# Second convolution: the unit border copies move from the Vector engine to the Scalar engine, with the split, low-part and table hand-offs between engines rearranged

A Trainium2 kernel in raw Bass, reviewed for correctness before it was run.

## The reference

~~~python
import numpy as np
import jax
import jax.numpy as jnp
def _softmax(x, axis=-1):
    return jax.nn.softmax(x, axis=axis)
def _gelu(x):
    return jax.nn.gelu(x, approximate=True)
def _silu(x):
    return jax.nn.silu(x)
def _sigmoid(x):
    return jax.nn.sigmoid(x)
def _layernorm(x, axis=-1, eps=1e-5):
    m = jnp.mean(x, axis=axis, keepdims=True)
    v = jnp.var(x, axis=axis, keepdims=True)
    return (x - m) / jnp.sqrt(v + eps)
def _scatter_add(tgt, idx, src, axis=0):
    return tgt.at[idx].add(src)
def _segment_sum(src, seg, n):
    return jax.ops.segment_sum(src, seg, n)
kernel_name = 'mk_conv_preact_d2_conv_nchw8_758457'
def setup_inputs(seed: int = 0):
    np.random.seed(seed)
    _w = jnp.asarray
    def _rec_inputs():
        import jax
        import jax.numpy as jnp
        _gk = jax.random.key(seed)
        x = 1.508e-05 + 1 * jax.random.normal(jax.random.fold_in(_gk, 1), (8, 8, 1024, 1024), jnp.float32)
        return x
    x = _rec_inputs()
    def _L0_conv_setup():
        import jax, jax.numpy as jnp
        from jax import lax
        import numpy as np
        K = 13
        SIGMA = 6.0
        C = 8
        PAD = K // 2
        def _scipy_gaussian_kernel_2d(kernel_size: int, sigma: float) -> np.ndarray:
            radius = int(4.0 * sigma + 0.5)
            x = np.arange(-radius, radius + 1, dtype=np.float64)
            g1d = np.exp(-0.5 / (sigma * sigma) * x * x)
            g1d /= g1d.sum()
            delta = np.zeros(kernel_size, dtype=np.float64)
            delta[kernel_size // 2] = 1.0
            padded = np.pad(delta, radius, mode='symmetric')
            k1d = np.convolve(padded, g1d, mode='valid')
            k2d = np.outer(k1d, k1d)
            return k2d.astype(np.float32)
        key = jax.random.key(seed)
        x = jax.random.normal(key, (8, C, 1024, 1024), dtype=jnp.float32)
        k2d = _scipy_gaussian_kernel_2d(K, SIGMA)
        w = jnp.tile(jnp.asarray(k2d)[None, None], (C, 1, 1, 1))
        return {'x': x, 'w': w}
    _L0_conv_all = _L0_conv_setup()
    _L0_conv_in = {k: v for k, v in _L0_conv_all.items() if k in ('w', )}
    del _L0_conv_all
    def _L1_conv_setup():
        import jax, jax.numpy as jnp
        import numpy as np
        from jax import lax
        TEMPERATURE = 1.0
        def binarize(w, temperature=TEMPERATURE):
            replace = jnp.clip(w, -1.0, 1.0)
            mean = jnp.mean(jnp.abs(w), axis=(-1, -2, -3), keepdims=True)
            binary = jnp.sign(jnp.clip(w / max(temperature, 0.0), -1.0, 1.0))
            return (lax.stop_gradient(binary - replace) + replace) * mean
        key = jax.random.key(seed)
        k1, k2, k3 = jax.random.split(key, 3)
        x = jax.random.normal(k1, (16, 8, 1024, 1024), dtype=jnp.float32)
        weight = jax.random.normal(k2, (8, 8, 3, 3), dtype=jnp.float32)
        bias = jax.random.normal(k3, (8,), dtype=jnp.float32)
        return {'x': x, 'weight': weight, 'bias': bias}
    _L1_conv_all = _L1_conv_setup()
    _L1_conv_in = {k: v for k, v in _L1_conv_all.items() if k in ('weight', 'bias', )}
    del _L1_conv_all
    return {
        "x": x,
        "L0_conv_w": _L0_conv_in["w"],
        "L1_conv_weight": _L1_conv_in["weight"],
        "L1_conv_bias": _L1_conv_in["bias"],
    }
def reference(x, L0_conv_w, L1_conv_weight, L1_conv_bias):
    import jax
    import jax.numpy as jnp
    def _L0_conv_ref(x, w):
        import jax, jax.numpy as jnp
        from jax import lax
        import numpy as np
        K = 13
        SIGMA = 6.0
        C = 8
        PAD = K // 2
        def _scipy_gaussian_kernel_2d(kernel_size: int, sigma: float) -> np.ndarray:
            radius = int(4.0 * sigma + 0.5)
            x = np.arange(-radius, radius + 1, dtype=np.float64)
            g1d = np.exp(-0.5 / (sigma * sigma) * x * x)
            g1d /= g1d.sum()
            delta = np.zeros(kernel_size, dtype=np.float64)
            delta[kernel_size // 2] = 1.0
            padded = np.pad(delta, radius, mode='symmetric')
            k1d = np.convolve(padded, g1d, mode='valid')
            k2d = np.outer(k1d, k1d)
            return k2d.astype(np.float32)
        xp = jnp.pad(x, ((0, 0), (0, 0), (PAD, PAD), (PAD, PAD)), mode='reflect')
        out = lax.conv_general_dilated(xp, w, window_strides=(1, 1), padding='VALID', dimension_numbers=('NCHW', 'OIHW', 'NCHW'), feature_group_count=C)
        return out
    def _L1_conv_ref(x, weight, bias):
        import jax, jax.numpy as jnp
        import numpy as np
        from jax import lax
        TEMPERATURE = 1.0
        def binarize(w, temperature=TEMPERATURE):
            replace = jnp.clip(w, -1.0, 1.0)
            mean = jnp.mean(jnp.abs(w), axis=(-1, -2, -3), keepdims=True)
            binary = jnp.sign(jnp.clip(w / max(temperature, 0.0), -1.0, 1.0))
            return (lax.stop_gradient(binary - replace) + replace) * mean
        w = binarize(weight)
        xp = jnp.pad(x, ((0, 0), (0, 0), (1, 1), (1, 1)), mode='edge')
        out = lax.conv_general_dilated(xp, w, window_strides=(1, 1), padding='VALID', lhs_dilation=(1, 1), rhs_dilation=(1, 1), dimension_numbers=('NCHW', 'OIHW', 'NCHW'), feature_group_count=1)
        return out + bias[None, :, None, None]
    def _gn(v, G=4, eps=1e-5):
        B_, C_, H_, W_ = v.shape
        g = v.reshape(B_, G, C_ // G, H_, W_)
        m = jnp.mean(g, axis=(2, 3, 4), keepdims=True)
        s = jnp.var(g, axis=(2, 3, 4), keepdims=True)
        return ((g - m) / jnp.sqrt(s + eps)).reshape(v.shape)
    def _ln_c(v, eps=1e-6):
        m = jnp.mean(v, axis=1, keepdims=True)
        s = jnp.var(v, axis=1, keepdims=True)
        return (v - m) / jnp.sqrt(s + eps)
    def _ln_t(v, eps=1e-5):
        m = jnp.mean(v, axis=-1, keepdims=True)
        s = jnp.var(v, axis=-1, keepdims=True)
        return (v - m) / jnp.sqrt(s + eps)
    def _to_tokens(v):
        B_, C_, H_, W_ = v.shape
        return v.reshape(B_, C_, H_ * W_).transpose(0, 2, 1)
    def _from_tokens(t, like):
        B_, C_, H_, W_ = like.shape
        return t.transpose(0, 2, 1).reshape(B_, C_, H_, W_)
    x = x + _L0_conv_ref(_gn(x), L0_conv_w)
    x = x + _L1_conv_ref(_gn(x), L1_conv_weight, L1_conv_bias)
    return x
_drawn_inputs = setup_inputs
def setup_inputs(seed=0):
    import zlib
    import numpy as np
    out = dict(_drawn_inputs(seed))
    spreads = {}
    factors = {'L0_conv_w': 24.349}
    for name, (base, spread) in spreads.items():
        noise = np.random.default_rng([zlib.crc32(name.encode()), seed]).standard_normal(out[name].shape)
        drawn = base * np.exp(spread * noise) if base else spread * noise
        out[name] = jnp.asarray(drawn.astype(out[name].dtype))
    for name, factor in factors.items():
        out[name] = (out[name] * factor).astype(out[name].dtype)
    return out
~~~

## The kernel before

This version passed the check below.

~~~python
B, C, H, W = 8, 8, 1024, 1024
NCH = B * C
GROUP_CH = 2
NG = NCH // GROUP_CH
GPB = C // GROUP_CH
P = 128
K0, PAD0 = 13, 6
RB, CB = 16, 8
A_OUT, J_OUT = H // RB, W // CB
A_IN, J_IN = A_OUT + 1, J_OUT + 2
CH = CB // 2
R_SIDE = RB + K0 - 1
P_SIDE = R_SIDE * CH
P_HALF = RB * CH
NBLK = 2 * 2 + 1
XCOLS = A_IN * J_IN
EDGE = (H * W - (A_IN - 2) * RB * (J_IN - 3) * CB) // P
NCHUNK = 5
CH_A = A_IN // NCHUNK
TILES = 4
A_T = A_OUT // TILES
GSCALE = 16.0
WSCALE = 1024.0
EPS = 1e-5
WIN, STEP = 16, 14
NWIN = -(-H // STEP)
RPB = NWIN * STEP
UNITS = B * NWIN // 2
UPB = NWIN // 2
Q_ROWS = B * RPB + 2
UN = 8
def build(nc, xb, edge, band, w0, centre, bias0, band1, w1, bias1, gmask, y1, y2):
    from contextlib import ExitStack
    import concourse.bass as bass
    from concourse import mybir
    F32, F16 = mybir.dt.float32, mybir.dt.float16
    ALU, ACT, AX = mybir.AluOpType, mybir.ActivationFunctionType, mybir.AxisListType
    RADD = bass.bass_isa.ReduceOp.add
    ds = bass.ds
    CREDIT = 1
    with ExitStack() as ctx:
        def sb(name, shape, dt=F32):
            return ctx.enter_context(nc.sbuf_tensor(name, shape, dt))
        def sem(name):
            return ctx.enter_context(nc.semaphore(name))
        psum = [ctx.enter_context(nc.psum_tensor(f"acc{s}", [P, 4, 512], F32)) for s in range(2)]
        xs = [sb(f"x{s}", [P, XCOLS]) for s in range(4)]
        CHUNK, BANDC = CH_A * J_IN, NBLK * P
        work = sb("work", [P, 2 * CHUNK + 2 * BANDC])
        nrm = [work[:, s * CHUNK:(s + 1) * CHUNK] for s in range(2)]
        bandf = [work[:, 2 * CHUNK + s * BANDC:2 * CHUNK + (s + 1) * BANDC] for s in range(2)]
        yst = [sb(f"y1_{s}", [P, 2048]) for s in range(2)]
        edge_buf = sb("edge_buf", [P, 2 * GROUP_CH * EDGE])
        edges = [edge_buf[:, s * GROUP_CH * EDGE:(s + 1) * GROUP_CH * EDGE] for s in range(2)]
        wtmp = sb("wtmp", [P, NBLK * P])
        whi = [sb(f"whi{s}", [P, NBLK * P], F16) for s in range(4)]
        wlo = [sb(f"wlo{s}", [P, NBLK * P], F16) for s in range(4)]
        ctr = sb("ctr", [P, NBLK * P])
        side = [sb(f"side{s}", [P, A_T, 2 * J_IN], F16) for s in range(2)]
        wmax = sb("wmax", [P, C])
        w0s = xs[3][:, 0:C * K0 * K0].rearrange("p (c k) -> p c k", c=C)
        zero = xs[2][:, 0:640]
        ystat = sb("ystat", [P, 2 * NCH])
        bias_c = sb("bias_c", [P, NCH])
        NBN = 16
        xbn = sb("xbn", [P, (2 * NBN + 1) * 6])
        ybn = sb("ybn", [P, 2 * TILES * 4 * 6])
        mv = sb("mv", [P, 2])
        pool_gate, dve_gate = sb("pool_gate", [P, 4]), sb("dve_gate", [P, 1])
        ymv = sb("ymv", [P, 2])
        credit = sb("credit", [P, 24])
        msum = sb("msum", [P, 1])
        vpart = sb("vpart", [P, 1])
        vsum = sb("vsum", [P, 1])
        dev = sb("dev", [P, 1])
        var = sb("var", [P, 1])
        root = sb("root", [P, 1])
        rroot = sb("rroot", [P, 1])
        twice = sb("twice", [P, 1])
        rsig = sb("rsig", [P, 1])
        sigma = sb("sigma", [P, 1])
        total = sb("total", [P, 1])
        rtot = sb("rtot", [P, 1])
        mean = sb("mean", [P, 1])
        gain = [sb(f"gain{s}", [P, 1]) for s in range(2)]
        shift = [sb(f"shift{s}", [P, 1]) for s in range(2)]
        unscale = [sb(f"unscale{s}", [P, 1]) for s in range(4)]
        level = [sb(f"level{s}", [P, 1]) for s in range(4)]
        PIECES = 4
        piece_rows = [0] + [A_IN - 16 * (PIECES - 1 - n) for n in range(PIECES)]
        piece_loaded = [[sem(f"piece_loaded{c}_{n}") for n in range(PIECES)] for c in range(GROUP_CH)]
        x_loaded = [sem(f"x_loaded{s}") for s in range(4)]
        edge_loaded = [sem(f"edge_loaded{s}") for s in range(2)]
        band_loaded = [sem(f"band_loaded{s}") for s in range(2)]
        const_loaded = sem("const_loaded")
        zero_ready = sem("zero_ready")
        zero_stored = sem("zero_stored")
        wmax_ready = sem("wmax_ready")
        dve_step = sem("dve_step")
        part_mean_ready = sem("part_mean_ready")
        mean_summed = sem("mean_summed")
        part_var_ready = sem("part_var_ready")
        var_summed = sem("var_summed")
        var_ready = sem("var_ready")
        root_ready = sem("root_ready")
        gain_ready = sem("gain_ready")
        band_read = sem("band_read")
        weights_ready = sem("weights_ready")
        norm_ready = sem("norm_ready")
        hi_ready = sem("hi_ready")
        whi_ready = sem("whi_ready")
        split_ready = sem("split_ready")
        side_ready = sem("side_ready")
        tile_done = sem("tile_done")
        evac_done = [sem(f"evac_done{s}") for s in range(2)]
        ystat_done = [sem(f"ystat_done{s}") for s in range(2)]
        yaggr_done = sem("yaggr_done")
        ystat_kept = sem("ystat_kept")
        y_stored = [sem(f"y_stored{s}") for s in range(2)]
        xv = [x[:].rearrange("p (a j) -> p a j", a=A_IN) for x in xs]
        parts = [v.bitcast(F16) for v in xv]
        hiv = [v[:, :, 0:J_IN] for v in parts]
        lov = [v[:, :, J_IN:2 * J_IN] for v in parts]
        UC = 2 * W
        JP = J_OUT + 2
        yin = [xs[2 * (s // 4)][:, (s % 4) * UC:(s % 4 + 1) * UC] for s in range(UN)]
        u_nrm = [work[:, s * UC:(s + 1) * UC] for s in range(2)]
        u_parts = [xs[1][:, s * 2 * CB * JP:(s + 1) * 2 * CB * JP].bitcast(F16)
                   .rearrange("p (w h c j) -> p w h c j", w=2, h=2, c=CB) for s in range(4)]
        yout = [xs[3][:, s * UC:(s + 1) * UC] for s in range(4)]
        NB1 = 3 * P
        SETUP0 = C * K0 * K0
        b1f, pos, neg = [xs[3][:, SETUP0 + n * NB1:SETUP0 + (n + 1) * NB1] for n in range(3)]
        sign = sb("sign", [P, NB1], F16)
        w1s = sb("w1s", [P, C * 9])
        wabs = sb("wabs", [P, 1])
        oscale = sb("oscale", [P, 1])
        bias_p = sb("bias_p", [P, 1])
        mask = sb("mask", [P, NG])
        ones = sb("ones", [P, UPB])
        gain_u, shift_u = sb("gain_u", [P, UNITS]), sb("shift_u", [P, UNITS])
        mean_b, shift_b, gain_b = sb("mean_b", [P, B]), sb("shift_b", [P, B]), sb("gain_b", [P, B])
        pm, cm, dv, dv2, pv, cv = [edge_buf[:, n * NCH:(n + 1) * NCH] for n in range(6)]
        gm, gms, vr, rt, rrt, tw, tw2, rs, sel, sel2, gv = [
            edge_buf[:, 6 * NCH + n * NG:6 * NCH + (n + 1) * NG] for n in range(11)]
        yin_loaded = [sem(f"yin_loaded{s}") for s in range(UN)]
        u_step = sem("u_step")
        signs_ready = sem("signs_ready")
        pm_ready, cm_ready, pv_ready, cv_ready = sem("pm_ready"), sem("cm_ready"), sem("pv_ready"), sem("cv_ready")
        vr_ready, rt_ready, tables_ready = sem("vr_ready"), sem("rt_ready"), sem("tables_ready")
        u_norm_ready, u_hi_ready, u_lo_ready = sem("u_norm_ready"), sem("u_hi_ready"), sem("u_lo_ready")
        u_split_ready = sem("u_split_ready")
        u_conv_done = sem("u_conv_done")
        added = [sem(f"added{s}") for s in range(UN)]
        stored = [sem(f"stored{s}") for s in range(4)]
        SPLIT_CREDIT = 2
        EARLY = B - 1
        PASSES = UNITS // UN
        def added_before(v, back, i):
            return added[(v - back) % UN], CREDIT + i + 1 + (v - back) // UN
        CHUNKS = {4: range(0, 3), 5: range(3, 5), 6: range(5, 8), 7: range(8, 10)}
        FIRST_STEP = {2: 1, 3: 9}
        PREP_STEPS = 9 + 3 * GROUP_CH
        block = ctx.enter_context(nc.Block())
        @block.sync
        def _(sp):
            def load_group(G, gi, first=False):
                for c in range(GROUP_CH):
                    k, s = GROUP_CH * G + c, (GROUP_CH * gi + c) % 4
                    if not first:
                        sp.wait_ge(tile_done, TILES * (k - 3))
                    sp.dma_start(xs[s][:], xb[ds(k, 1), :, :].rearrange("k p e -> p (k e)")).then_inc(x_loaded[s], 16)
                sp.dma_start(edges[gi % 2], edge[ds(G, 1), :, :].rearrange("g p e -> p (g e)")).then_inc(edge_loaded[gi % 2], 16)
            def load_bands(G, gi, first=False):
                for c in range(GROUP_CH):
                    if not first:
                        sp.wait_ge(band_read, GROUP_CH * (G - 1) + c + 1)
                    sp.dma_start(bandf[c], band[(GROUP_CH * gi + c) % C]).then_inc(band_loaded[c], 16)
            def load_pieces(c):
                for n in range(PIECES):
                    cols = slice(piece_rows[n] * J_IN, piece_rows[n + 1] * J_IN)
                    sp.dma_start(xs[c][:, cols], xb[c, :, cols]).then_inc(piece_loaded[c][n], 16)
            load_pieces(0)
            sp.dma_start(w0s, w0.partition_broadcast(P)).then_inc(const_loaded, 16)
            sp.dma_start(ctr[:], centre).then_inc(const_loaded, 16)
            for dst, src in ((bias_c[:], bias0), (b1f, band1), (w1s[:], w1), (bias_p[:], bias1), (mask[:], gmask)):
                sp.dma_start(dst, src).then_inc(const_loaded, 16)
            load_bands(0, 0, first=True)
            sp.dma_start(edges[0], edge[0]).then_inc(edge_loaded[0], 16)
            load_pieces(1)
            sp.wait_ge(zero_ready, 1)
            for b in range(B):
                rows = y1[:, b * RPB + H + 2:(b + 1) * RPB, :].rearrange("c q w -> c (q w)").rearrange("c (s w) -> c s w", s=16)
                sp.dma_start(rows, zero[:, 0:rows.shape[2]]).then_inc(zero_stored, 16)
            rows = y1[:, B * RPB:B * RPB + 2, :].rearrange("c q w -> c (q w)").rearrange("c (s w) -> c s w", s=16)
            sp.dma_start(rows, zero[:, 0:rows.shape[2]]).then_inc(zero_stored, 16)
            sp.wait_ge(zero_stored, 16 * (B + 1))
            sp.wait_ge(signs_ready, 1)
            load_group(1, 1, first=True)
            def load_unit(u, s):
                for w in range(2):
                    q = STEP * (2 * u + w)
                    sp.dma_start(yin[s][:, w * W:(w + 1) * W],
                                 y1[:, ds(q, WIN), :].rearrange("c q w -> q c w")).then_inc(yin_loaded[s], 16)
            def step(b, gi, has_band, has_x):
                g = GPB * b + gi
                if isinstance(g, int) and g == NG - 1:
                    sp.wait_ge(tile_done, TILES * (NCH - 2))
                    for s in range(2):
                        sp.wait_ge(y_stored[s], CREDIT + 48 * C * EARLY)
                    for u in range(4):
                        load_unit(u, u)
                if has_band:
                    load_bands(g + 1, gi + 1)
                for t in range(2 * TILES):
                    c, tc, s = t // TILES, t % TILES, t % 2
                    ch = GROUP_CH * gi + c
                    q = RPB * b + 1 + RB * A_T * tc
                    sp.wait_ge(evac_done[s], CREDIT + 4 * g + t // 2 + 1)
                    rows = y1[ch:ch + 1, ds(q, RB * A_T), :].rearrange("k (a r) w -> (k r) a w", r=RB)
                    rows = rows.rearrange("r a (c j) -> r c a j", c=CB)
                    rows = rows.rearrange("r c a j -> (r c) a j")
                    sp.dma_start(rows, yst[s][:].rearrange("p (a j) -> p a j", a=A_T)).then_inc(y_stored[s], 16)
                    if tc == 0:
                        sp.dma_start(y1[ch, ds(q - 1, 1), :].rearrange("q (c j) -> (q c) j", c=CB),
                                     yst[s][0:CB, 0:J_OUT]).then_inc(y_stored[s], 16)
                    if tc == TILES - 1:
                        sp.dma_start(y1[ch, ds(q + RB * A_T, 1), :].rearrange("q (c j) -> (q c) j", c=CB),
                                     yst[s][P - CB:P, 2048 - J_OUT:2048]).then_inc(y_stored[s], 16)
                if has_x:
                    load_group(g + 2, gi + 2)
            with sp.Fori(0, B - 1) as b:
                for gi in range(GPB):
                    step(b, gi, True, True)
            for gi in range(GPB):
                step(B - 1, gi, gi < 3, gi < 2)
            for s in range(2):
                sp.wait_ge(y_stored[s], CREDIT + 48 * NCH)
            LEAD = 6
            for u in range(4, LEAD):
                load_unit(u, u)
            def unit_step(i, last):
                for v in range(UN):
                    u = UN * i + v
                    if not last or v + LEAD < UN:
                        sp.wait_ge(*added_before(v, UN - LEAD, i))
                        load_unit(u + LEAD, (v + LEAD) % UN)
                    sp.wait_ge(*added_before(v, 0, i))
                    q = 2 * STEP * u
                    sp.dma_start(y2[ds(q, 2 * STEP), :, :].rearrange("(w r) c e -> (r c) w e", w=2),
                                 yout[v % 4][C:P - C, :].rearrange("p (w e) -> p w e", w=2)).then_inc(stored[v % 4], 16)
            with sp.Fori(0, PASSES - 1) as i:
                unit_step(i, False)
            unit_step(PASSES - 1, True)
            for s in range(4):
                sp.wait_ge(stored[s], CREDIT + 16 * UNITS // 4)
        @block.gpsimd
        def _(pool):
            nc.gpsimd.memset(zero, 0.0).then_inc(zero_ready, 1)
            nc.gpsimd.memset(pool_gate[:], 0.0).then_inc(zero_ready, 1)
            pool.wait_ge(zero_ready, 2)
            with pool.Fori(0, NG) as g:
                pool.wait_ge(part_mean_ready, g + 1)
                nc.gpsimd.tensor_tensor(pool_gate[:, 0:1], pool_gate[:, 1:2], pool_gate[:, 2:3], ALU.add)
                nc.gpsimd.partition_all_reduce(msum[:], mv[:, 0:1], P, RADD).then_inc(mean_summed, 1)
                pool.wait_ge(part_var_ready, g + 1)
                nc.gpsimd.tensor_tensor(pool_gate[:, 0:1], pool_gate[:, 1:2], pool_gate[:, 2:3], ALU.add)
                nc.gpsimd.partition_all_reduce(vsum[:], vpart[:], P, RADD).then_inc(var_summed, 1)
            for n, (b0, b1) in enumerate(((0, EARLY), (EARLY, B))):
                cols = slice(b0 * C, b1 * C)
                pool.wait_ge(pm_ready, n + 1)
                nc.gpsimd.partition_all_reduce(cm[:, cols], pm[:, cols], P, RADD).then_inc(cm_ready, 1)
                pool.wait_ge(pv_ready, n + 1)
                nc.gpsimd.partition_all_reduce(cv[:, cols], pv[:, cols], P, RADD).then_inc(cv_ready, 1)
        @block.tensor
        def _(pe):
            with pe.Fori(0, NCH // 4) as i:
                for s in range(4):
                    k = 4 * i + s
                    pe.wait_ge(weights_ready, k + 1)
                    for t in range(TILES):
                        n = TILES * s + t
                        chunks = -(-(A_T * (t + 1) + 1) // CH_A)
                        pe.wait_ge(split_ready, NCHUNK * k + chunks)
                        pe.wait_ge(evac_done[n % 2], CREDIT + 8 * i + n // 2)
                        for blk in range(NBLK):
                            if blk == NBLK - 1:
                                pe.wait_ge(side_ready, 16 * i + n + 1)
                            for wt, part in ((whi, 0), (whi, 1), (wlo, 0)):
                                for bank in range(4):
                                    if blk < NBLK - 1:
                                        a, j = A_T * t + 4 * bank + blk // 2, blk % 2
                                        src = (hiv, lov)[part][s][:, a:a + 4, j:j + J_OUT]
                                        wts = wt[s][:, blk * P:(blk + 1) * P]
                                    else:
                                        j = part * J_IN + 2
                                        src = side[n % 2][0:P_SIDE, 4 * bank:4 * bank + 4, j:j + J_OUT]
                                        wts = wt[s][0:P_SIDE, blk * P:(blk + 1) * P]
                                    mm = nc.tensor.matmul(psum[n % 2][:, bank, :], wts, src,
                                                          start=(blk == 0 and wt is whi and part == 0),
                                                          stop=(blk == NBLK - 1 and wt is wlo))
                        mm.then_inc(tile_done, 1)
            pe.wait_ge(signs_ready, 1)
            for s in range(2):
                pe.wait_ge(evac_done[s], CREDIT + 2 * NCH)
            with pe.Fori(0, PASSES) as i:
                for v in range(UN):
                    pe.wait_ge(u_split_ready, SPLIT_CREDIT + UN * i + v + 1)
                    pe.wait_ge(*added_before(v, 2, i))
                    for tap in (1, 0, 2):
                        wt = sign[:, tap * P:(tap + 1) * P]
                        for win in range(2):
                            for half in range(2):
                                out = psum[v % 2][:, 2 * win + half, :]
                                for part in range(2):
                                    src = u_parts[v % 4][:, win, part]
                                    lo, hi = 4 * half, 4 * half + 4
                                    first, last = tap == 1 and part == 0, tap == 2 and part == 1
                                    if tap == 0 and half == 0:
                                        nc.tensor.matmul(out[:, J_OUT:], wt, src[:, 0:3, 1:1 + J_OUT],
                                                         start=False, stop=False)
                                        mm = nc.tensor.matmul(out[:, 0:J_OUT], wt, src[:, CB - 1, 0:J_OUT],
                                                              start=False, stop=False)
                                    elif tap == 2 and half == 1:
                                        nc.tensor.matmul(out[:, 0:3 * J_OUT], wt, src[:, 5:8, 1:1 + J_OUT],
                                                         start=False, stop=False)
                                        mm = nc.tensor.matmul(out[:, 3 * J_OUT:], wt, src[:, 0, 2:2 + J_OUT],
                                                              start=False, stop=last)
                                    else:
                                        mm = nc.tensor.matmul(out, wt, src[:, lo + tap - 1:hi + tap - 1, 1:1 + J_OUT],
                                                              start=first, stop=last)
                    mm.then_inc(u_conv_done, 1)
        @block.scalar
        def _(act):
            def take_root(G):
                act.wait_ge(var_ready, G + 1)
                nc.scalar.activation(root[:], var[:], ACT.Sqrt).then_inc(root_ready, 1)
            def normalise(G, gi, j):
                s, q = (GROUP_CH * gi + j // NCHUNK) % 4, j % NCHUNK
                if j == 0:
                    act.wait_ge(gain_ready, G + 1)
                if not (isinstance(G, int) and G == 0 and j < 2):
                    act.wait_ge(split_ready, 2 * NCHUNK * G + j - 1)
                src = xs[s][:, q * CH_A * J_IN:(q + 1) * CH_A * J_IN]
                nc.scalar.activation(nrm[j % 2], src, ACT.Identity, bias=shift[gi % 2][:],
                                     scale=gain[gi % 2][:]).then_inc(norm_ready, 1)
                act.wait_ge(norm_ready, 2 * NCHUNK * G + j + 1)
                nc.scalar.activation(hiv[s][:, q * CH_A:(q + 1) * CH_A, :],
                                     nrm[j % 2].rearrange("p (a j) -> p a j", a=CH_A), ACT.Identity).then_inc(hi_ready, 1)
            def evacuate(g, gi, t):
                c, tc, s = t // TILES, t % TILES, t % 2
                k = GROUP_CH * g + c
                act.wait_ge(tile_done, 8 * g + t + 1)
                act.wait_ge(ystat_done[s], CREDIT + 4 * g + t // 2)
                act.wait_ge(y_stored[s], CREDIT + 48 * k + (0, 0, 32, 16)[tc])
                nc.scalar.activation(yst[s][:], psum[s][:].rearrange("p b e -> p (b e)"), ACT.Identity,
                                     bias=level[(GROUP_CH * gi + c) % 4][:], scale=unscale[(GROUP_CH * gi + c) % 4][:]).then_inc(evac_done[s], 1)
            take_root(0)
            for j in range(2 * NCHUNK):
                normalise(0, 0, j)
            def table_root(n, b0, b1):
                act.wait_ge(vr_ready, n + 1)
                cols = slice(b0 * GPB, b1 * GPB)
                nc.scalar.activation(rt[:, cols], vr[:, cols], ACT.Sqrt).then_inc(rt_ready, 1)
            def split_unit(i, v):
                u = UN * i + v
                act.wait_ge(yin_loaded[v], 32 * (i + 1))
                act.wait_ge(u_split_ready, SPLIT_CREDIT + u - 1)
                nc.scalar.activation(u_nrm[v % 2], yin[v], ACT.Identity, bias=shift_u[:, ds(u, 1)],
                                     scale=gain_u[:, ds(u, 1)]).then_inc(u_norm_ready, 1)
                if not (isinstance(i, int) and u < 4):
                    act.wait_ge(*added_before(v, 4, i))
                act.wait_ge(u_norm_ready, u + 1)
                nc.scalar.activation(u_parts[v % 4][:, :, 0, :, 1:1 + J_OUT],
                                     u_nrm[v % 2].rearrange("p (w c j) -> p w c j", w=2, c=CB),
                                     ACT.Identity).then_inc(u_hi_ready, 1)
            def step(b, gi, has_next):
                g = GPB * b + gi
                for t in range(2 * TILES):
                    if not has_next and t == 2:
                        table_root(0, 0, EARLY)
                    if not has_next and t in (5, 6):
                        if t == 5:
                            act.wait_ge(tables_ready, 1)
                            act.wait_ge(split_ready, 2 * NCHUNK * NG)
                        split_unit(0, t - 5)
                    if has_next and t == 2:
                        take_root(g + 1)
                    if has_next:
                        for j in CHUNKS.get(t, ()):
                            normalise(g + 1, gi + 1, j)
                    evacuate(g, gi, t)
            with act.Fori(0, B - 1) as b:
                for gi in range(GPB):
                    step(b, gi, True)
            for gi in range(GPB):
                step(B - 1, gi, gi < GPB - 1)
            for v in range(2, 4):
                split_unit(0, v)
            table_root(1, EARLY, B)
            for v in range(4, UN):
                split_unit(0, v)
            act.wait_ge(tables_ready, 2)
            with act.Fori(1, PASSES) as i:
                for v in range(UN):
                    split_unit(i, v)
        @block.vector
        def _(dve):
            def prepare(G, gi, piece, xloads, edge_count):
                count = [FIRST_STEP.get(piece, 0)]
                def link(ins):
                    count[0] += 1
                    ins.then_inc(dve_step, 1)
                    dve.wait_ge(dve_step, PREP_STEPS * G + count[0])
                m, ga, sh = mean, gain[gi % 2], shift[gi % 2]
                if piece in (0, 1):
                    c = piece
                    s = (GROUP_CH * gi + c) % 4
                    if xloads is not None:
                        dve.wait_ge(x_loaded[s], 16 * xloads)
                    for n in range(NBN):
                        if xloads is None and n % 4 == 0:
                            dve.wait_ge(piece_loaded[c][n // 4], 16)
                        a0, a1 = 1 + 4 * n, min(1 + 4 * (n + 1), A_IN - 1)
                        nc.vector.bn_stats(xbn[:, (c * NBN + n) * 6:(c * NBN + n + 1) * 6],
                                           xv[s][:, a0:a1, 1:J_IN - 2])
                    if c == 1:
                        dve.wait_ge(edge_loaded[gi % 2], 16 * edge_count)
                        link(nc.vector.bn_stats(xbn[:, 2 * NBN * 6:], edges[gi % 2]))
                        nc.vector.memset(dve_gate[:], 0.0)
                        nc.vector.bn_aggr(mv[:], xbn[:]).then_inc(part_mean_ready, 1)
                if piece == 2:
                    dve.wait_ge(mean_summed, G + 1)
                    link(nc.vector.tensor_scalar(m[:], msum[:], 1.0 / P, None, ALU.mult))
                    link(nc.vector.tensor_tensor(dev[:], mv[:, 0:1], m[:], ALU.subtract))
                    nc.vector.scalar_tensor_tensor(out=vpart[:], in0=dev[:], scalar=dev[:], in1=mv[:, 1:2],
                                                   op0=ALU.mult, op1=ALU.add).then_inc(part_var_ready, 1)
                    dve.wait_ge(var_summed, G + 1)
                    nc.vector.tensor_scalar(var[:], vsum[:], 1.0 / P, EPS, ALU.mult, ALU.add).then_inc(var_ready, 1)
                    dve.wait_ge(root_ready, G + 1)
                    link(nc.vector.reciprocal(rroot[:], root[:]))
                    link(nc.vector.scalar_tensor_tensor(out=twice[:], in0=var[:], scalar=rroot[:], in1=root[:],
                                                        op0=ALU.mult, op1=ALU.add))
                    link(nc.vector.tensor_scalar(sigma[:], twice[:], 0.5, None, ALU.mult))
                    link(nc.vector.reciprocal(rsig[:], sigma[:]))
                    link(nc.vector.tensor_scalar(ga[:], rsig[:], GSCALE, None, ALU.mult))
                    link(nc.vector.tensor_scalar(dev[:], m[:], -1.0, None, ALU.mult))
                    nc.vector.tensor_tensor(sh[:], dev[:], ga[:], ALU.mult).then_inc(gain_ready, 1)
                if piece == 3:
                    for c in range(GROUP_CH):
                        ch, slot = (GROUP_CH * gi + c) % C, (GROUP_CH * gi + c) % 4
                        link(nc.vector.tensor_tensor(total[:], wmax[:, ch:ch + 1], sigma[:], ALU.add))
                        nc.vector.tensor_tensor(level[slot][:], mean[:], bias_c[:, ch:ch + 1], ALU.add)
                        nc.vector.tensor_scalar(unscale[slot][:], total[:], 1.0 / (GSCALE * WSCALE), None, ALU.mult)
                        link(nc.vector.reciprocal(rtot[:], total[:]))
                        dve.wait_ge(band_loaded[c], 16 * (G + 1))
                        nc.vector.scalar_tensor_tensor(out=wtmp[:], in0=ctr[:], scalar=sigma[:], in1=bandf[c],
                                                       op0=ALU.mult, op1=ALU.add).then_inc(band_read, 1)
                        dve.wait_ge(band_read, GROUP_CH * G + c + 1)
                        link(nc.vector.tensor_scalar(wtmp[:], wtmp[:], rtot[:], WSCALE, ALU.mult, ALU.mult))
                        nc.vector.tensor_copy(whi[slot][:], wtmp[:]).then_inc(whi_ready, 1)
                        dve.wait_ge(whi_ready, GROUP_CH * G + c + 1)
                        nc.vector.tensor_tensor(wlo[slot][:], wtmp[:], whi[slot][:], ALU.subtract).then_inc(weights_ready, 1)
                for j in CHUNKS.get(piece, ()):
                    s, q = (GROUP_CH * gi + j // NCHUNK) % 4, j % NCHUNK
                    rows = slice(q * CH_A, (q + 1) * CH_A)
                    src = nrm[j % 2].rearrange("p (a j) -> p a j", a=CH_A)
                    dve.wait_ge(hi_ready, 2 * NCHUNK * G + j + 1)
                    nc.vector.tensor_tensor(lov[s][:, rows, :], src, hiv[s][:, rows, :], ALU.subtract)\
                      .then_inc(split_ready, 1)
            def copy_side(gi, t):
                s, a = (GROUP_CH * gi + t // TILES) % 4, A_T * (t % TILES)
                nc.vector.tensor_copy(side[t % 2][0:P_HALF], parts[s][0:P_HALF, a:a + A_T, :])
                nc.vector.tensor_copy(side[t % 2][P_HALF:P_SIDE], parts[s][0:P_SIDE - P_HALF, a + 1:a + A_T + 1, :])\
                  .then_inc(side_ready, 1)
            def y_stats(g, gi, t):
                s = t % 2
                dve.wait_ge(evac_done[s], CREDIT + 4 * g + t // 2 + 1)
                for q in range(4):
                    ins = nc.vector.bn_stats(ybn[:, (4 * t + q) * 6:(4 * t + q + 1) * 6],
                                             yst[s][:, q * 512:(q + 1) * 512])
                ins.then_inc(ystat_done[s], 1)
                if t % TILES == TILES - 1:
                    c = t // TILES
                    dve.wait_ge(ystat_done[s], CREDIT + 4 * g + t // 2 + 1)
                    nc.vector.memset(dve_gate[:], 0.0)
                    nc.vector.bn_aggr(ymv[:], ybn[:, c * TILES * 24:(c + 1) * TILES * 24]).then_inc(yaggr_done, 1)
                    dve.wait_ge(yaggr_done, GROUP_CH * g + c + 1)
                    nc.vector.tensor_copy(ystat[:, ds(2 * (GROUP_CH * g + c), 2)], ymv[:]).then_inc(ystat_kept, 1)
            for col, slot_free in enumerate(evac_done + ystat_done + y_stored + added + stored):
                nc.vector.memset(credit[:, col:col + 1], 0.0).then_inc(slot_free, CREDIT)
            nc.vector.memset(credit[:, 23:24], 0.0).then_inc(u_split_ready, SPLIT_CREDIT)
            table_steps = [0]
            def table_link(ins):
                table_steps[0] += 1
                ins.then_inc(u_step, 1)
                dve.wait_ge(u_step, table_steps[0])
            def prepare_signs():
                nc.vector.tensor_scalar(pos, b1f, 0.0, None, ALU.is_gt)
                table_link(nc.vector.tensor_scalar(neg, b1f, 0.0, None, ALU.is_lt))
                nc.vector.tensor_tensor(sign[:], pos, neg, ALU.subtract)
                table_link(nc.vector.tensor_reduce(wabs[:], w1s[:], AX.X, ALU.add, apply_absolute_value=True))
                nc.vector.tensor_scalar(oscale[:], wabs[:], 1.0 / (C * 9 * GSCALE), None, ALU.mult)
                nc.vector.memset(ones[:], 1.0).then_inc(signs_ready, 1)
            def tables(n, b0, b1):
                ch, gr, bs = slice(b0 * C, b1 * C), slice(b0 * GPB, b1 * GPB), slice(b0, b1)
                st = ystat[:].rearrange("p (k m) -> p m k", m=2)
                pair = lambda t: t[:, ch].rearrange("p (g c) -> p g c", c=GROUP_CH)
                dve.wait_ge(ystat_kept, C * b1)
                nc.vector.tensor_tensor(pm[:, ch], st[:, 0, ch], bias_c[:, ch], ALU.subtract).then_inc(pm_ready, 1)
                dve.wait_ge(cm_ready, n + 1)
                table_link(nc.vector.tensor_reduce(gms[:, gr], pair(cm), AX.X, ALU.add))
                table_link(nc.vector.tensor_scalar(gm[:, gr], gms[:, gr], 1.0 / (P * GROUP_CH), None, ALU.mult))
                for c in range(GROUP_CH):
                    ins = nc.vector.tensor_tensor(pair(dv)[:, :, c], pair(pm)[:, :, c], gm[:, gr], ALU.subtract)
                table_link(ins)
                table_link(nc.vector.tensor_tensor(dv2[:, ch], dv[:, ch], dv[:, ch], ALU.mult))
                nc.vector.tensor_tensor(pv[:, ch], dv2[:, ch], st[:, 1, ch], ALU.add).then_inc(pv_ready, 1)
                dve.wait_ge(cv_ready, n + 1)
                table_link(nc.vector.tensor_reduce(gv[:, gr], pair(cv), AX.X, ALU.add))
                nc.vector.tensor_scalar(vr[:, gr], gv[:, gr], 1.0 / (P * GROUP_CH), EPS, ALU.mult, ALU.add)\
                  .then_inc(vr_ready, 1)
                dve.wait_ge(rt_ready, n + 1)
                table_link(nc.vector.reciprocal(rrt[:, gr], rt[:, gr]))
                table_link(nc.vector.tensor_tensor(tw[:, gr], vr[:, gr], rrt[:, gr], ALU.mult))
                table_link(nc.vector.tensor_tensor(tw2[:, gr], tw[:, gr], rt[:, gr], ALU.add))
                table_link(nc.vector.tensor_scalar(tw[:, gr], tw2[:, gr], 0.5 / GSCALE, None, ALU.mult))
                table_link(nc.vector.reciprocal(rs[:, gr], tw[:, gr]))
                nc.vector.tensor_tensor(sel[:, gr], rs[:, gr], mask[:, gr], ALU.mult)
                table_link(nc.vector.tensor_tensor(sel2[:, gr], gm[:, gr], mask[:, gr], ALU.mult))
                own = lambda t: t[:, gr].rearrange("p (b g) -> p b g", g=GPB)
                nc.vector.tensor_reduce(gain_b[:, bs], own(sel), AX.X, ALU.add)
                table_link(nc.vector.tensor_reduce(mean_b[:, bs], own(sel2), AX.X, ALU.add))
                table_link(nc.vector.scalar_tensor_tensor(out=shift_b[:, bs], in0=mean_b[:, bs], scalar=bias_p[:],
                                                          in1=gain_b[:, bs], op0=ALU.add, op1=ALU.mult))
                for b in range(b0, b1):
                    cols = slice(b * UPB, (b + 1) * UPB)
                    nc.vector.tensor_scalar(gain_u[:, cols], ones[:], gain_b[:, b:b + 1], None, ALU.mult)
                    ins = nc.vector.tensor_scalar(shift_u[:, cols], ones[:], shift_b[:, b:b + 1], -1.0,
                                                  ALU.mult, ALU.mult)
                ins.then_inc(tables_ready, 1)
            def low_part(u, v):
                dve.wait_ge(u_hi_ready, u + 1)
                src = u_nrm[v % 2].rearrange("p (w c j) -> p w c j", w=2, c=CB)
                dst = u_parts[v % 4]
                nc.vector.tensor_tensor(dst[:, :, 1, :, 1:1 + J_OUT], src, dst[:, :, 0, :, 1:1 + J_OUT],
                                        ALU.subtract).then_inc(u_lo_ready, 1)
            def borders(u, v):
                dst = u_parts[v % 4]
                dve.wait_ge(u_lo_ready, u + 1)
                nc.vector.tensor_copy(dst[:, :, :, CB - 1, 0:1], dst[:, :, :, 0, 1:2])
                nc.vector.tensor_copy(dst[:, :, :, 0, J_OUT + 1:J_OUT + 2],
                                      dst[:, :, :, CB - 1, J_OUT:J_OUT + 1]).then_inc(u_split_ready, 1)
            for piece in range(2 * TILES):
                if piece == 1:
                    dve.wait_ge(const_loaded, 16 * 7)
                    nc.vector.tensor_reduce(wmax[:], w0s, AX.X, ALU.max, apply_absolute_value=True).then_inc(wmax_ready, 1)
                    dve.wait_ge(wmax_ready, 1)
                    prepare_signs()
                prepare(0, 0, piece, None, 1)
                if piece in (5, 6):
                    if piece == 5:
                        dve.wait_ge(split_ready, NCHUNK)
                    copy_side(0, piece - 5)
            def step(b, gi, has_next):
                g = GPB * b + gi
                for t in range(2 * TILES):
                    if has_next:
                        n = 2 * b + (gi + 1) // 2 + 1
                        prepare(g + 1, gi + 1, t, n - gi % 2, n)
                    if not has_next:
                        if t == 1:
                            tables(0, 0, EARLY)
                        if t in (6, 7):
                            low_part(t - 6, t - 6)
                            borders(t - 6, t - 6)
                    y_stats(g, gi, t)
                    if t < 2 * TILES - 2:
                        dve.wait_ge(split_ready, 2 * NCHUNK * g + NCHUNK * ((t + 2) // TILES + 1))
                        copy_side(gi, t + 2)
                    elif has_next:
                        dve.wait_ge(split_ready, 2 * NCHUNK * (g + 1) + NCHUNK)
                        copy_side(gi + 1, t + 2 - 2 * TILES)
            with dve.Fori(0, B - 1) as b:
                for gi in range(GPB):
                    step(b, gi, True)
            for gi in range(GPB):
                step(B - 1, gi, gi < GPB - 1)
            tables(1, EARLY, B)
            def unit_step(i, last):
                for v in range(UN):
                    u = UN * i + v
                    ahead = not last or v + 2 < UN
                    if ahead:
                        low_part(u + 2, (v + 2) % UN)
                    dve.wait_ge(u_conv_done, u + 1)
                    dve.wait_ge(stored[v % 4], CREDIT + 16 * (2 * i + v // 4))
                    nc.vector.scalar_tensor_tensor(out=yout[v % 4], in0=psum[v % 2][:].rearrange("p b e -> p (b e)"),
                                                   scalar=oscale[:], in1=yin[v], op0=ALU.mult, op1=ALU.add)\
                      .then_inc(added[v], 1)
                    if ahead:
                        borders(u + 2, (v + 2) % UN)
            with dve.Fori(0, PASSES - 1) as i:
                unit_step(i, False)
            unit_step(PASSES - 1, True)
def layouts(x, w0, w1, bias):
    import numpy as np
    xp = np.pad(x, ((0, 0), (0, 0), (PAD0, PAD0), (PAD0, PAD0)), mode="reflect")
    full = np.zeros((B, C, A_IN * RB, J_IN * CB), x.dtype)
    full[:, :, :H + 2 * PAD0, :W + 2 * PAD0] = xp
    blocks = full.reshape(NCH, A_IN, RB, J_IN, CB)
    blocks = blocks.reshape(NCH, A_IN, RB, J_IN, 2, CH).transpose(0, 4, 2, 5, 1, 3)
    r0, r1, c0, c1 = RB, RB * (A_IN - 1), CB, CB * (J_IN - 2)
    y0, y1, x0, x1 = PAD0, PAD0 + H, PAD0, PAD0 + W
    rest = [xp[:, :, y0:r0, x0:x1], xp[:, :, r1:y1, x0:x1], xp[:, :, r0:r1, x0:c0], xp[:, :, r0:r1, c1:x1]]
    rest = np.concatenate([r.reshape(NCH, -1) for r in rest], axis=1)
    edge = rest.reshape(NG, GROUP_CH, P, EDGE).transpose(0, 2, 1, 3)
    half, r, c4, bi, bj, ro, co = np.meshgrid(*[np.arange(n) for n in (2, RB, CH, 2, 2, RB, CB)], indexing="ij")
    dy, dx = RB * bi + r - ro, CB * bj + CH * half + c4 - co
    whole = [d.reshape(P, 4, P) for d in (dy, dx)]
    r, c4, ro, co = np.meshgrid(*[np.arange(n) for n in (P // CH, CH, RB, CB)], indexing="ij")
    sides = [d.reshape(P, 1, P) for d in (np.where(r < R_SIDE, r - ro, -1), 2 * CB + c4 - co)]
    dy, dx = [np.concatenate([a, b], axis=1) for a, b in zip(whole, sides)]
    ok = (dy >= 0) & (dy < K0) & (dx >= 0) & (dx < K0)
    band = np.zeros((C,) + ok.shape, w0.dtype)
    band[:, ok] = w0[:, 0][:, dy[ok], dx[ok]]
    centre = ((dy == PAD0) & (dx == PAD0)).astype(np.float32)
    ri, ci, tap, ro, co = np.meshgrid(*[np.arange(n) for n in (WIN, C, 3, WIN, C)], indexing="ij")
    dy = ri - ro + 1
    ok = (dy >= 0) & (dy < 3) & (ro >= 1) & (ro <= STEP)
    band1 = np.zeros(ok.shape, w1.dtype)
    band1[ok] = w1[co[ok], ci[ok], dy[ok], tap[ok]]
    gmask = np.tile(np.arange(GPB)[None, :] == (np.arange(P) % C // GROUP_CH)[:, None], (1, B)).astype(np.float32)
    return {
        "xb": blocks.reshape(NCH, P, XCOLS), "edge": edge.reshape(NG, P, GROUP_CH * EDGE),
        "band": band.reshape(C, P, NBLK * P), "w0": w0.reshape(C, K0 * K0),
        "centre": centre.reshape(P, NBLK * P),
        "bias0": np.tile(bias, (P, B)), "band1": band1.reshape(P, 3 * P),
        "w1": np.tile(w1.reshape(C, C * 9), (WIN, 1)), "bias1": np.tile(bias.reshape(C, 1), (WIN, 1)),
        "gmask": gmask,
    }
def kernel(x, L0_conv_w, L1_conv_weight, L1_conv_bias):
    import numpy as np
    import concourse.bacc as bacc
    from concourse import mybir
    from concourse.bass_utils import run_bass_kernel_spmd
    nc = bacc.Bacc("TRN2", target_bir_lowering=False, num_devices=1)
    arrays, args = {}, []
    laid = layouts(np.asarray(x), np.asarray(L0_conv_w), np.asarray(L1_conv_weight), np.asarray(L1_conv_bias))
    for name, a in laid.items():
        a = np.ascontiguousarray(a)
        arrays["in_" + name] = a
        args.append(nc.dram_tensor("in_" + name, a.shape, mybir.dt.from_np(a.dtype), kind="ExternalInput").ap())
    F32 = mybir.dt.float32
    y1 = nc.dram_tensor("y1", (C, Q_ROWS, W), F32, kind="ExternalOutput").ap()
    y2 = nc.dram_tensor("y2", (B * RPB, C, W), F32, kind="ExternalOutput").ap()
    build(nc, *args, y1, y2)
    r = run_bass_kernel_spmd(nc, [arrays], core_ids=[0])
    out = np.asarray(r.results[0]["y2"]).reshape(B, RPB, C, CB, J_OUT)[:, :H]
    return np.ascontiguousarray(out.transpose(0, 2, 1, 4, 3)).reshape(B, C, H, W)
~~~

## The change

The second convolution splits each unit into fp16 high and low parts and fills two border columns per unit before the matmuls. The change takes the two small border copies off the Vector queue, which also carries the low-part subtraction and the final add, and issues them from the Scalar engine. The Scalar engine fills the borders of unit u-1 just after splitting unit u, so the wait for the low part is covered by other work. The initial credit moves to `u_lo_ready`, which now frees `u_nrm`, and `u_split_ready` counts only finished borders.

~~~diff
--- before.py
+++ after.py
@@ -304,9 +304,9 @@
             for s in range(2):
                 pe.wait_ge(evac_done[s], CREDIT + 2 * NCH)
             with pe.Fori(0, PASSES) as i:
                 for v in range(UN):
-                    pe.wait_ge(u_split_ready, SPLIT_CREDIT + UN * i + v + 1)
+                    pe.wait_ge(u_split_ready, UN * i + v + 1)
                     pe.wait_ge(*added_before(v, 2, i))
                     for tap in (1, 0, 2):
                         wt = sign[:, tap * P:(tap + 1) * P]
                         for win in range(2):
@@ -364,17 +364,23 @@
                 nc.scalar.activation(rt[:, cols], vr[:, cols], ACT.Sqrt).then_inc(rt_ready, 1)
             def split_unit(i, v):
                 u = UN * i + v
                 act.wait_ge(yin_loaded[v], 32 * (i + 1))
-                act.wait_ge(u_split_ready, SPLIT_CREDIT + u - 1)
+                act.wait_ge(u_lo_ready, SPLIT_CREDIT + u - 1)
                 nc.scalar.activation(u_nrm[v % 2], yin[v], ACT.Identity, bias=shift_u[:, ds(u, 1)],
                                      scale=gain_u[:, ds(u, 1)]).then_inc(u_norm_ready, 1)
                 if not (isinstance(i, int) and u < 4):
                     act.wait_ge(*added_before(v, 4, i))
                 act.wait_ge(u_norm_ready, u + 1)
                 nc.scalar.activation(u_parts[v % 4][:, :, 0, :, 1:1 + J_OUT],
                                      u_nrm[v % 2].rearrange("p (w c j) -> p w c j", w=2, c=CB),
                                      ACT.Identity).then_inc(u_hi_ready, 1)
+            def borders(i, v):
+                dst = u_parts[v % 4]
+                act.wait_ge(u_lo_ready, SPLIT_CREDIT + UN * i + v + 1)
+                nc.scalar.activation(dst[:, :, :, CB - 1, 0:1], dst[:, :, :, 0, 1:2], ACT.Identity)
+                nc.scalar.activation(dst[:, :, :, 0, J_OUT + 1:J_OUT + 2],
+                                     dst[:, :, :, CB - 1, J_OUT:J_OUT + 1], ACT.Identity).then_inc(u_split_ready, 1)
             def step(b, gi, has_next):
                 g = GPB * b + gi
                 for t in range(2 * TILES):
                     if not has_next and t == 2:
@@ -383,8 +389,10 @@
                         if t == 5:
                             act.wait_ge(tables_ready, 1)
                             act.wait_ge(split_ready, 2 * NCHUNK * NG)
                         split_unit(0, t - 5)
+                        if t == 6:
+                            borders(0, 0)
                     if has_next and t == 2:
                         take_root(g + 1)
                     if has_next:
                         for j in CHUNKS.get(t, ()):
@@ -394,17 +402,19 @@
                 for gi in range(GPB):
                     step(b, gi, True)
             for gi in range(GPB):
                 step(B - 1, gi, gi < GPB - 1)
-            for v in range(2, 4):
+            for v in range(2, UN):
                 split_unit(0, v)
-            table_root(1, EARLY, B)
-            for v in range(4, UN):
-                split_unit(0, v)
+                borders(0, v - 1)
+                if v == 3:
+                    table_root(1, EARLY, B)
             act.wait_ge(tables_ready, 2)
             with act.Fori(1, PASSES) as i:
                 for v in range(UN):
                     split_unit(i, v)
+                    borders(i - (v == 0), (v - 1) % UN)
+            borders(PASSES - 1, UN - 1)
         @block.vector
         def _(dve):
             def prepare(G, gi, piece, xloads, edge_count):
                 count = [FIRST_STEP.get(piece, 0)]
@@ -488,9 +498,9 @@
                     dve.wait_ge(yaggr_done, GROUP_CH * g + c + 1)
                     nc.vector.tensor_copy(ystat[:, ds(2 * (GROUP_CH * g + c), 2)], ymv[:]).then_inc(ystat_kept, 1)
             for col, slot_free in enumerate(evac_done + ystat_done + y_stored + added + stored):
                 nc.vector.memset(credit[:, col:col + 1], 0.0).then_inc(slot_free, CREDIT)
-            nc.vector.memset(credit[:, 23:24], 0.0).then_inc(u_split_ready, SPLIT_CREDIT)
+            nc.vector.memset(credit[:, 23:24], 0.0).then_inc(u_lo_ready, SPLIT_CREDIT)
             table_steps = [0]
             def table_link(ins):
                 table_steps[0] += 1
                 ins.then_inc(u_step, 1)
@@ -544,14 +554,8 @@
                 src = u_nrm[v % 2].rearrange("p (w c j) -> p w c j", w=2, c=CB)
                 dst = u_parts[v % 4]
                 nc.vector.tensor_tensor(dst[:, :, 1, :, 1:1 + J_OUT], src, dst[:, :, 0, :, 1:1 + J_OUT],
                                         ALU.subtract).then_inc(u_lo_ready, 1)
-            def borders(u, v):
-                dst = u_parts[v % 4]
-                dve.wait_ge(u_lo_ready, u + 1)
-                nc.vector.tensor_copy(dst[:, :, :, CB - 1, 0:1], dst[:, :, :, 0, 1:2])
-                nc.vector.tensor_copy(dst[:, :, :, 0, J_OUT + 1:J_OUT + 2],
-                                      dst[:, :, :, CB - 1, J_OUT:J_OUT + 1]).then_inc(u_split_ready, 1)
             for piece in range(2 * TILES):
                 if piece == 1:
                     dve.wait_ge(const_loaded, 16 * 7)
                     nc.vector.tensor_reduce(wmax[:], w0s, AX.X, ALU.max, apply_absolute_value=True).then_inc(wmax_ready, 1)
@@ -572,9 +576,8 @@
                         if t == 1:
                             tables(0, 0, EARLY)
                         if t in (6, 7):
                             low_part(t - 6, t - 6)
-                            borders(t - 6, t - 6)
                     y_stats(g, gi, t)
                     if t < 2 * TILES - 2:
                         dve.wait_ge(split_ready, 2 * NCHUNK * g + NCHUNK * ((t + 2) // TILES + 1))
                         copy_side(gi, t + 2)
@@ -589,18 +592,15 @@
             tables(1, EARLY, B)
             def unit_step(i, last):
                 for v in range(UN):
                     u = UN * i + v
-                    ahead = not last or v + 2 < UN
-                    if ahead:
+                    if not last or v + 2 < UN:
                         low_part(u + 2, (v + 2) % UN)
                     dve.wait_ge(u_conv_done, u + 1)
                     dve.wait_ge(stored[v % 4], CREDIT + 16 * (2 * i + v // 4))
                     nc.vector.scalar_tensor_tensor(out=yout[v % 4], in0=psum[v % 2][:].rearrange("p b e -> p (b e)"),
                                                    scalar=oscale[:], in1=yin[v], op0=ALU.mult, op1=ALU.add)\
                       .then_inc(added[v], 1)
-                    if ahead:
-                        borders(u + 2, (v + 2) % UN)
             with dve.Fori(0, PASSES - 1) as i:
                 unit_step(i, False)
             unit_step(PASSES - 1, True)
 def layouts(x, w0, w1, bias):
~~~

## The check

The check is the build for the chip, then a run in the instruction-level simulator with its race detector on. The run must end, and the outputs must be finite and agree with the reference within bounds. The ways it can end:

A. it passes
B. a data race: two accesses to the same memory (SBUF, PSUM or DRAM) that nothing orders, a PSUM bank conflict among them
C. a semaphore race: a wait that different increments can meet, or an increment or clear that is not ordered with a wait and can change what the wait sees
D. deadlock or hang: instructions wait on each other for ever, whether the build finds the cycle, the simulator stops, or the run times out
E. NaN or inf turns up in an output or on the way
F. wrong values: finite, but they differ from the reference by more than the check allows
G. a read of memory that was never written or still holds another tile's data, or an access out of bounds
H. the build refuses the kernel: no space, an operand or instruction that the hardware rules do not allow, or a check of the builder such as low-precision accumulation
I. the chip stops the program with an error

## The review, before the run

**Riskiest: the order of waits around the second table pass.** The Scalar engine now waits for the Vector engine's low parts inside its own stream, so both orders must be laid side by side.

Scalar, after the last group:
- v=2: `split_unit(0, 2)`, `borders(0, 1)`.
- v=3: `split_unit(0, 3)`, `borders(0, 2)`, and only then `table_root(1, EARLY, B)`.

Vector, in the last group and after it:
- t=6: `low_part(0, 0)`; t=7: `low_part(1, 1)`.
- Then `tables(1, EARLY, B)`.
- Then `unit_step`, whose first trip issues `low_part(u + 2, ...)`, which is unit 2.

Values of `u_lo_ready`:
- The credit memset gives 2, and low parts 0 and 1 bring it to 4.
- `split_unit(0, 2)` needs 2+2-1 = 3 and passes. `borders(0, 1)` needs 2+1+1 = 4 and passes. `split_unit(0, 3)` needs 4 and passes.
- `borders(0, 2)` executes `act.wait_ge(u_lo_ready, SPLIT_CREDIT + UN * i + v + 1)` = 5. The fifth increment is low part 2.

Low part 2 lies behind `tables(1, EARLY, B)`, which stops at `dve.wait_ge(rt_ready, n + 1)` = 2. `rt_ready` stands at 1 from `table_root(0, 0, EARLY)`. Its second increment comes from `table_root(1, EARLY, B)`, which sits behind `borders(0, 2)` in the Scalar queue.

Scalar waits for Vector and Vector waits for Scalar. No other code increments either semaphore. The old order had no such cycle: splits 2 and 3 needed only borders 0 and 1, which Vector issued before `tables(1, ...)`.

The other engines then stall. PE finishes units 0 and 1 and waits for `u_split_ready` 3. SP waits for `added[0]`. GpSimd has already delivered `cv_ready` 2, so it does not hold up the table pass.

**Earlier hand-off, t=6 of the last group: safe.** `borders(0, 0)` needs `u_lo_ready` 3. Vector reaches `low_part(0, 0)` after `y_stats` of tile 5, and Scalar evacuated tile 5 before the border wait. `low_part(0, 0)` comes before `y_stats` of tile 6, so there is no cycle here.

**Reuse of `u_nrm`: safe.** `act.wait_ge(u_lo_ready, SPLIT_CREDIT + u - 1)` means low parts 0..u-2 are complete, and low part u-2, which reads the same half and itself waited for that unit's high part, is among these.

**Borders reading `u_parts`: safe.** The high part goes through `u_hi_ready` to `low_part` and back through `u_lo_ready`. The low part is ordered by that same wait.

**Borders overwriting `u_parts`: safe.** `split_unit(u)` already waits on `added_before(v, 4, i)`, and borders for u follow it on the same queue. For the first four units, `xs[1]` last held channel 61. Scalar's `tile_done` waits in group 31 and its wait for `split_ready` 320 cover that.

**PE reads: safe.** `u_split_ready` has one increment per unit, on the second border copy, matching `UN * i + v + 1`. The Scalar queue is in order, so the first copy precedes it. That wait covers both parts transitively.

**Loop counts: consistent.** `borders(i - (v == 0), (v - 1) % UN)` covers unit 7 of the previous pass, and the final `borders(PASSES - 1, UN - 1)` covers the last unit. Every unit gets exactly one border.

**Low-part overwrite: safe.** Vector rewrites slot (u+2)%4 only after its own wait on `u_conv_done` for unit u-2.

**Shapes and numerics: safe.** The border copies are [128, 2, 2, 1] in fp16, SBUF to SBUF. Scalar already writes fp16 at odd starts. An Identity copy of fp16 through fp32 is exact.

**Least trust:** `borders(0, v - 1)` at v=3, placed ahead of `table_root(1, EARLY, B)`.

Chances: A 2%, B 1%, C 1%, D 94%, E 0%, F 1%, G 0%, H 1%, I 0%.

Forecast: D.

## The result

The version deadlocked.

~~~text
DeadlockException: Deadlock detected!
simulate(): machine quiescent with 20 timeline(s) still parked — deadlock:
  core 0 I-2215: parked on SemWait { wait: SyncWait { sync_type: semaphore, id: 164, ant_name: Some("u_split_ready"), wait_mode: sem_ge_reg, wait_value: None, wait_reg: Some("PE_tmp_2211") }, receive_overhead_ns: 12 }
  core 0 I-3369: parked on SemWait { wait: SyncWait { sync_type: semaphore, id: 163, ant_name: Some("u_lo_ready"), wait_mode: sem_ge_imm, wait_value: Some(5), wait_reg: None }, receive_overhead_ns: 8 }
  core 0 I-3370: parked on DeviceAcquire { device: Engine { engine: Activation, component: WAIT_STAGE }, role: OTHER, parts: DeviceParts { mask: 65535, mode: 0 } }
  core 0 I-3372: parked on DeviceAcquire { device: Engine { engine: Activation, component: WAIT_STAGE }, role: OTHER, parts: DeviceParts { mask: 65535, mode: 0 } }
  core 0 I-3374: parked on DeviceAcquire { device: Engine { engine: Activation, component: WAIT_STAGE }, role: OTHER, parts: DeviceParts { mask: 65535, mode: 0 } }
  core 0 I-5526: parked on SemWait { wait: SyncWait { sync_type: semaphore, id: 159, ant_name: Some("rt_ready"), wait_mode: sem_ge_imm, wait_value: Some(2), wait_reg: None }, receive_overhead_ns: 7 }
  core 0 I-5528: parked on DeviceAcquire { device: Engine { engine: DVE, component: WAIT_STAGE }, role: OTHER, parts: DeviceParts { mask: 65535, mode: 0 } }
  core 0 I-5530: parked on DeviceAcquire { device: Engine { engine: DVE, component: WAIT_STAGE }, role: OTHER, parts: DeviceParts { mask: 65535, mode: 0 } }
  core 0 I-5532: parked on DeviceAcquire { device: Engine { engine: DVE, component: WAIT_STAGE }, role: OTHER, parts: DeviceParts { mask: 65535, mode: 0 } }
  core 0 I-5534: parked on DeviceAcquire { device: Engine { engine: DVE, component: WAIT_STAGE }, role: OTHER, parts: DeviceParts { mask: 65535, mode: 0 } }
  core 0 I-5536: parked on DeviceAcquire { device: Engine { engine: DVE, component: WAIT_STAGE }, role: OTHER, parts: DeviceParts { mask: 65535, mode: 0 } }
  core 0 I-5537: parked on DeviceAcquire { device: Engine { engine: DVE, component: WAIT_STAGE }, role: OTHER, parts: DeviceParts { mask: 65535, mode: 0 } }
  core 0 I-5539: parked on DeviceAcquire { device: Engine { engine: DVE, component: WAIT_STAGE }, role: OTHER, parts: DeviceParts { mask: 65535, mode: 0 } }
  core 0 I-5540: parked on DeviceAcquire { device: Engine { engine: DVE, component: WAIT_STAGE }, role: OTHER, parts: DeviceParts { mask: 65535, mode: 0 } }
  core 0 I-5547: parked on DeviceAcquire { devic
~~~

## The repair

A later version passed the same check. Against the failing version:

~~~diff
--- before.py
+++ after.py
@@ -406,7 +406,7 @@
             for v in range(2, UN):
                 split_unit(0, v)
                 borders(0, v - 1)
-                if v == 3:
+                if v == 2:
                     table_root(1, EARLY, B)
             act.wait_ge(tables_ready, 2)
             with act.Fori(1, PASSES) as i:
~~~

## Why

The fault is where `table_root(1, EARLY, B)` stands relative to the new border copies on the Scalar queue. Vector's second table pass needs that root. Vector's low part for unit 2 comes after that table pass.

Scalar, in code order, once the last group is done:

1. v=2: `split_unit(0, v)` for unit 2, then `borders(0, v - 1)` for unit 1.
2. v=3: `split_unit(0, v)` for unit 3, then `borders(0, v - 1)` for unit 2.
3. Still v=3: `if v == 3:` and `table_root(1, EARLY, B)`, the only source of the second `rt_ready` increment.

Vector, in code order:

1. Last group, t=6 and t=7: `low_part(t - 6, t - 6)` for units 0 and 1.
2. `tables(1, EARLY, B)`, which holds `dve.wait_ge(rt_ready, n + 1)` with n=1, so 2.
3. `unit_step` with i=0, v=0: `low_part(u + 2, (v + 2) % UN)`, the low part of unit 2.

Only two sources raise `u_lo_ready`: the credit memset, by 2, and each low part, by 1. After the low parts of units 0 and 1 it stands at 4.

- `split_unit` waits for `SPLIT_CREDIT + u - 1`: 3 for unit 2 and 4 for unit 3. Both pass.
- `borders` waits for `SPLIT_CREDIT + UN * i + v + 1`: 4 for unit 1, which passes, and 5 for unit 2.

The fifth increment is the low part of unit 2, Vector's item 3, behind item 2. Item 2 waits for Scalar's item 3, which is behind the border wait in item 2 of its own queue. The cycle is closed.

The message shows both ends. I-3369 is parked on `u_lo_ready` with `wait_value: Some(5)`, and I-5526 on `rt_ready` with `wait_value: Some(2)`. The entries on the Activation and DVE `WAIT_STAGE` are instructions queued behind those two.

PE's wait on `u_split_ready` is a victim. Its value is in a register and not printed. By the code it is 3, since only the borders of units 0 and 1 have been issued. The printed log is cut off, so it does not show where SP stands; by the code that is the wait on `added[0]` for unit 0.

The version before had no such cycle. Its Scalar queue ran splits 2 and 3, then `table_root(1, EARLY, B)`. Those splits needed only `u_split_ready` values covered by the credit and the borders of units 0 and 1, and Vector issued those borders ahead of `tables(1, EARLY, B)`.

The repair changes one line: `if v == 3:` becomes `if v == 2:`. Scalar now issues split 2, the borders of unit 1 (value 4, reached by low part 1, which Vector issues ahead of `tables(1, EARLY, B)`) and then the root. Vector finishes its tables and issues low part 2, which has its high part from split 2. `u_lo_ready` reaches 5 and the borders of unit 2 proceed. This breaks the cycle itself and silences nothing: no wait is dropped and no count is changed. The later version passed the same check, race detector included.

These other changed lines have no part in the deadlock and stay as they were: the credit moved to `u_lo_ready`, PE's wait without `SPLIT_CREDIT`, the borders inside the `Fori` loop, and `borders(0, 0)` at t=6.

## On a chip

Yes, by the code the chip would hang too: the Scalar and Vector engines each run their own stream in order, and each of the two waits needs an increment that sits behind the other. The Trainium skill's "Debugging Trainium Hangs" page names an unsatisfiable set of semaphore waits as a cause of kernel hangs, which would end in an execute timeout; no chip run is shown.

## The review in hindsight

The review was right, and named the cycle whose two waits the tool printed. What decided it was writing the two engines' statements in order and giving `u_lo_ready` a value: 2 from the credit and 2 from the low parts make 4, against the 5 that `borders(0, 2)` needs. It then looked for the fifth increment and found it behind `tables(1, EARLY, B)`. Last, it found the root that this table pass needs behind the very border wait.

The printed waits, `u_lo_ready` at 5 and `rt_ready` at 2, match that working. The review also treated PE's and SP's waits as consequences; PE's `u_split_ready` wait is in the log, while SP's is not in the printed part. Its safe verdicts on the rest fit the repair, which moved one call and passed.

## What to carry to other kernels

When work moves from one engine's queue to another, its waits move too, and each now holds up everything behind it in the new queue. For each moved wait, find the exact increment that meets it, then list what stands before that increment on the other engine and check that none of it needs something placed after the moved wait. Look hardest at the prologue and at one-off steps between loops, such as a second table pass: here the counts over the steady loop were right and the single hand-off before it was not.
